# A change to a kernel

A Trainium2 kernel in raw Bass. Each change is traced through the code before it is run; then its result is given, and at the end why.

## The inputs

From the reference program:

~~~python
kernel_name = 'mk_gnn_preln_d4_gnn_r8_2a85a8'
~~~

The reference program's inputs, by name, type and shape:

~~~text
x: float32 [12500, 32]
src: int32 [212500]
dst: int32 [212500]
edge_type_16: int32 [212500]
edge_type_86: int32 [212500]
edge_weight: float32 [212500]
edge_weight1: float32 [212500, 1]
L0_gnn_weight: float32 [8, 32, 32]
L0_gnn_w_comp: float32 [16, 8]
L1_gnn_W: float32 [3, 32, 32]
L1_gnn_b: float32 [32]
L2_gnn_weight: float32 [16, 32, 32]
L2_gnn_w_comp: float32 [86, 16]
L2_gnn_self_loop_weight: float32 [32, 32]
L2_gnn_A1_w: float32 [32, 32]
L2_gnn_A1_b: float32 [32]
L2_gnn_A2_w: float32 [32, 32]
L2_gnn_A2_b: float32 [32]
L2_gnn_rel_emb: float32 [86, 32]
~~~

## The kernel

This version passes the check below. Parts that the changes do not touch are left out, as marked.

~~~python
from contextlib import ExitStack
import numpy as np
import concourse.bass as bass
from concourse import mybir
from concourse.alu_op_type import AluOpType as ALU
F32 = mybir.dt.float32
I32 = mybir.dt.int32
ACT = mybir.ActivationFunctionType
X_AXIS = mybir.AxisListType.X
P = 128
N = 12500
E = 212500
D = 32
R0, B0 = 16, 8
R2, B2 = 86, 16
NT = (N + P - 1) // P
NPAD = NT * P
TAIL = N - (NT - 1) * P
CH = 8
GROUP = CH * P
NG = (E + GROUP - 1) // GROUP
SLOTS = 4
STEPS = NG // SLOTS
PER_SUM = SLOTS + NG
LAST = E - (NG - 1) * GROUP
LP, LC = LAST // CH, LAST % CH
IC = (NG + SLOTS) * CH
WIN = 128
SW = NPAD + WIN
HG = NG // 2
BT = 14
NB = NT // BT
FT = 2 * STEPS
RP = R2 // 2
PAIR = 2 * (D + 1)
ROW2 = PAIR + D
HALF = [(0, 21), (21, 22)]
WB_DMAS = 12
BUILD = [(0, 0, 7), (0, 7, 7), (0, 14, 7), (1, 21, 7), (1, 28, 7), (1, 35, 7), (1, 42, 1)]
NBUILD = len(BUILD)
BANKS = 4
HALF_DONE = [3, NBUILD]
EPS = 1e-5
FAR = -1.0e6
def gnn_kernel(nc, x, src, dst, et16, et86, ew, ew1, w0, comp0, w1, b1, w2, comp2, selfw,
               a1w, a1b, a2w, a2b, rel, out):
    def scratch(name, shape, dt=F32):
        return nc.dram_tensor(name, shape, dt, kind="Internal").ap()
# ... lines 49 to 53 left out
    with ctx:
        def sb(name, shape, dt=F32):
            return ctx.enter_context(nc.sbuf_tensor(name, shape, dt))
        def sem(name):
            return ctx.enter_context(nc.semaphore(name))
# ... lines 59 to 66 left out
        drel = sb("drel", [P, (NG + 1) * CH])
        meta = sb("meta", [1, (NG + 1) * 2], I32)
        whole = sb("whole", [1, NG + 1], I32)
        X = sb("X", [P, NT * D])
        H = sb("H", [P, FT * D])
        O = sb("O", [P, FT * D])
# ... lines 73 to 75 left out
        big = sb("big", [P, SW])
        gbuf = sb("gbuf", [P, SLOTS, CH, ROW2])
        ibuf = sb("ibuf", [P, SLOTS, CH], I32)
        onehot = sb("onehot", [P, CH, WIN])
        prod = sb("prod", [P, CH, WIN])
        cur = sb("cur", [P, CH])
        score = sb("score", [P, CH])
        att = sb("att", [P, CH])
        msg = sb("msg", [P, CH, D])
# ... lines 85 to 88 left out
        ywin = sb("ywin", [D, WIN])
        yw = sb("yw", [WIN, D])
        tbuf = sb("tbuf", [P, 2, HALF[1][1] * ROW2])
        onehots = [onehot, tbuf[:, 0, 0:CH * WIN].rearrange("p (c w) -> p c w", w=WIN)]
        onehot_t = prod
        stage = tbuf[0:36, 0, 0:BT * P]
        t0buf = tbuf[:, 0, 0:2 * R0 * D].rearrange("p (a n) -> p a n", a=2)
# ... lines 96 to 108 left out
        iota = sb("iota", [P, WIN])
# ... lines 110 to 136 left out
        least = [big[0:1, 10752 + 256 * j:10752 + 256 * j + NG + 1] for j in range(2)]
# ... lines 138 to 154 left out
        base = sb("base", [P, 1])
# ... lines 156 to 158 left out
        ps_wide = ctx.enter_context(nc.psum_tensor("ps_wide", [P, 4, 512], F32))
        ps_agg = ctx.enter_context(nc.psum_tensor("ps_agg", [P, 512], F32))
        ps_t = ctx.enter_context(nc.psum_tensor("ps_t", [P, 512], F32))
        ps_z = ctx.enter_context(nc.psum_tensor("ps_z", [P, 512], F32))
        ps_h = ctx.enter_context(nc.psum_tensor("ps_h", [P, 512], F32))
# ... lines 164 to 205 left out
        s_t2 = [sem("table2_stored_0"), sem("table2_stored_1")]
# ... lines 207 to 217 left out
        s_cz = sem("self_product")
        s_free = sem("gather_slot_free")
        s_rows_known = sem("gather_row_numbers_laid_out")
        sums = [{n: sem(f"sum{s}_{n}") for n in ("onehot_ready", "sums_ready", "all_added", "added")[:3 if s == 3 else 4]}
                for s in range(5)]
        for s in range(5):
            sums[s]["gathered"] = [sem(f"sum{s}_gathered_{k}") for k in range(SLOTS)]
        attn, more = [{n: sem(f"attention_{m}_{n}") for n in ("y_window", "turned", "laid_out", "y_own", "scores",
                                                            "tanh", "messages")} for m in ("first", "more")]
        more["onehot_ready"] = sem("attention_more_onehot_ready")
        more["sums_ready"] = sem("attention_more_sums_ready")
        WIDTH = [D, D, D, ROW2, D]
        CHN = [D + 3, D, D, D, D]
        IDX = [idx_a, idx_h, idx_h, idx_a, idx_h]
        TABLE = [table0, nodes[0], nodes[1], table2, nodes[3]]
        X3 = X[:, :].rearrange("p (t c) -> p t c", c=D)
        def cols(t, i, w):
            return t[:, bass.ds(i * (BT * w), BT * w)]
        def by_tile(a, c=D):
            return a.rearrange("p (t c) -> p t c", c=c)
        def over(a, n):
            return a.unsqueeze(2).to_broadcast([P, a.shape[1], n])
        def carry_wait(eng):
            eng.sem_inc(s_carry, 1)
        def each_whole_tile(eng, g, done, step):
            now = eng.value_load(whole[0:1, bass.ds(g + 1, 1)], min_val=0, max_val=NT)
            before = eng.snap(done, min_val=0, max_val=NT)
            with eng.If(now > before):
                with eng.Fori(before, now) as t:
                    step(t)
            eng.reg_mov(done, now)
        def first_then_loop(eng, n):
            yield 0
            with eng.Fori(1, n) as i:
                yield i
        block = ctx.enter_context(nc.Block())
        @block.sync
        def _(sp):
            def edge_array(to, a, done, n=E):
                c0 = (NG - 1) * CH
                sp.dma_start(to[:, 0:c0].rearrange("p (g c) -> p g c", c=CH),
                             a[0:(NG - 1) * GROUP].rearrange("(g p c) -> p g c", p=P, c=CH)).then_inc(done, 16)
                at = (NG - 1) * GROUP
                full, rest = (n - at) // CH, (n - at) % CH
# ... lines 262 to 384 left out
        def _(act):
            def turn_tile(f, t):
                s = tile[f]
                act.wait_ge(s["h_turned"], t + 1)
                nc.scalar.copy(hst[:, :], H[:, bass.ds(t * D, D)]).then_inc(s["h_staged"], 1)
                act.wait_ge(s["h_turned"], t + 2)
                act.wait_ge(s["made"], t + 1)
                nc.scalar.copy(ht[0:D, :], ps_h[0:D, 0:P]).then_inc(s["ht_ready"], 1)
            def roots(n, width):
                return nc.scalar.activation(stat[:, 1:1 + width, :], stat[:, 1:1 + width, :], ACT.Sqrt)
            def lay_out_rows(s):
                q = sums[s]
                for k in range(SLOTS):
                    nc.scalar.copy(ibuf[:, k, :], IDX[s][:, k * CH:(k + 1) * CH]).then_inc(s_rows_known, 1)
                if s == 2:
                    done = act.alloc_register("act_tiles")
                    act.reg_mov(done, 0)
                with act.Fori(0, STEPS) as i:
                    for k in range(SLOTS):
                        act.wait_ge(q["gathered"][k], (i + 1) * (16 * CH))
                        nc.scalar.copy(ibuf[:, k, :], IDX[s][:, bass.ds(i * (SLOTS * CH) + (SLOTS + k) * CH, CH)]
                                       ).then_inc(s_rows_known, 1)
                        if s == 2:
                            each_whole_tile(act, i * SLOTS + k, done, tile_rows)
                    if s == 1:
                        for j in range(2):
                            turn_tile(1, 2 * i + j)
            def y_window(start, ready):
                nc.scalar.copy(ywin[:, :], big[64:64 + D, bass.ds(start, WIN)]).then_inc(ready, 1)
            def lay_out_turned(done):
                nc.scalar.copy(onehot_t[:, :, :].rearrange("p c w -> p (c w)"), wide[:, 0:CH * WIN])
                nc.scalar.copy(yw[:, :], ps_wide[:, 3, 0:D]).then_inc(done, 1)
            def attend():
                q = sums[3]
                for k in range(SLOTS):
                    nc.scalar.copy(ibuf[:, k, :], IDX[3][:, k * CH:(k + 1) * CH]).then_inc(s_rows_known, 1)
                count = act.alloc_register("act_more")
                act.reg_mov(count, 0)
                at = act.alloc_register("act_at")
                start = act.value_load(meta[0:1, 0:1], min_val=0, max_val=N - 1)
                y_window(start, attn["y_window"])
                act.wait_ge(attn["turned"], 1)
                lay_out_turned(attn["laid_out"])
                with act.Fori(0, STEPS) as i:
                    for k in range(SLOTS):
                        g = i * SLOTS + k
                        next_start = act.value_load(meta[0:1, bass.ds(g * 2 + 2, 1)], min_val=0, max_val=N - 1)
                        y_window(next_start, attn["y_window"])
                        act.wait_ge(attn["scores"], g + 1)
                        nc.scalar.activation(att[:, :], score[:, :], ACT.Tanh).then_inc(attn["tanh"], 1)
                        act.wait_ge(q["gathered"][k], (i + 1) * (16 * CH))
                        nc.scalar.copy(ibuf[:, k, :], IDX[3][:, bass.ds(i * (SLOTS * CH) + (SLOTS + k) * CH, CH)]
                                       ).then_inc(s_rows_known, 1)
                        act.wait_ge(attn["turned"], g + 2)
                        carry_wait(act)
                        act.wait_ge(attn["y_own"], g + 1)
                        lay_out_turned(attn["laid_out"])
                        windows = act.value_load(meta[0:1, bass.ds(g * 2 + 1, 1)], min_val=1, max_val=NT)
                        with act.If(windows > 1):
                            first = act.value_load(meta[0:1, bass.ds(g * 2, 1)], min_val=0, max_val=N - 1)
                            act.reg_mov(at, first)
                            with act.Fori(1, windows) as w:
                                act.reg_add(count, count, 1)
                                act.reg_add(at, at, WIN)
                                n = act.snap(count)
                                y_window(act.snap(at, min_val=0, max_val=NPAD), more["y_window"])
                                act.wait_ge(more["turned"], n)
                                lay_out_turned(more["laid_out"])
                                act.wait_ge(more["scores"], n)
                                nc.scalar.activation(att[:, :], score[:, :], ACT.Tanh).then_inc(more["tanh"], 1)
            def tile_rows(t):
                m = tile[2]
                act.wait_ge(s_final, t + 1)
                nc.scalar.copy(sums_t[:, :], big[0:D, bass.ds(t * P, P)]).then_inc(m["staged"], 1)
                act.wait_ge(s_var[2], t + 1)
                nc.scalar.activation(tdev[:, :], tdev[:, :], ACT.Sqrt).then_inc(s_std[2], 1)
                act.wait_ge(m["h_turned"], t + 1)
                nc.scalar.copy(ht[0:D, :], ps_h[0:D, 0:P]).then_inc(m["ht_ready"], 1)
                act.wait_ge(m["made"], t + 1)
                nc.scalar.copy(big[64:64 + D, bass.ds(t * P, P)], ps_t[0:D, 0:P])
                nc.scalar.copy(xh[:, :], ps_t[:, P:P + D])
                act.drain()
                for r, (h, r0, n) in enumerate(BUILD):
                    half0, half_n = HALF[h]
                    rows = tbuf[:, h, 0:half_n * ROW2].rearrange("p (r c) -> p r c", c=ROW2)
                    if r0 == half0:
                        with act.If(t > 0):
                            act.wait_ge(s_t2[h], t * 16)
                            carry_wait(act)
                        nc.scalar.copy(rows[:, :, PAIR:ROW2], xh[:, :].unsqueeze(1).to_broadcast([P, half_n, D]))
                    act.wait_ge(s_round, t * NBUILD + r + 1)
                    nc.scalar.copy(rows[:, r0 - half0:r0 - half0 + n, 0:PAIR],
                                   ps_wide[:, r % BANKS, 0:n * PAIR].rearrange("p (r c) -> p r c", c=PAIR)).then_inc(s_copied, 1)
            def stage_blocks(e, norm=None, width=1):
                act.wait_ge(sums[e]["all_added"], 1)
                s = blk[e]
                for i in first_then_loop(act, NB):
                    if not isinstance(i, int):
                        act.wait_ge(s["turned"], i)
                    nc.scalar.copy(stage[0:CHN[e], :], big[0:CHN[e], bass.ds(i * (BT * P), BT * P)]).then_inc(s["staged"], 1)
                    if e == 3:
                        nc.scalar.copy(cst[:, :], cols(O, i, D)).then_inc(s_cst, 1)
                        act.wait_ge(s_ct, i + 1)
                        act.wait_ge(s["turned"], i + 1)
                        nc.scalar.copy(stage[0:D, :], wide[0:D, 0:BT * P]).then_inc(s_ctc, 1)
                        act.wait_ge(s_cz, i + 1)
                    if norm is not None:
                        act.wait_ge(s_var[norm], i + 1)
                        roots(norm, width).then_inc(s_std[norm], 1)
# ... lines 494 to 497 left out
            nc.scalar.copy(w0f[:, :], ps_z[0:D, :]).then_inc(s_w0c, 1)
            act.wait_ge(tile[0]["h_ready"], 1)
            with act.Fori(0, NT) as t:
                turn_tile(0, t)
# ... lines 502 to 505 left out
            stage_blocks(1)
            act.sem_inc(s_copied, BANKS)
            lay_out_rows(2)
            act.wait_ge(s_idx2, 1)
            attend()
            stage_blocks(3, 3)
            lay_out_rows(4)
            stage_blocks(4)
        @block.tensor
        def _(pe):
            def turn_tile(f, t):
                s = tile[f]
                pe.wait_ge(s["h_staged"], t + 1)
                nc.tensor.transpose(ps_h[0:D, 0:P], hst[:, :], ident[:, :]).then_inc(s["h_turned"], 1)
                pe.wait_ge(s["ht_ready"], t + 1)
            def windows_of_group(s, i, k, count):
                q, g = sums[s], i * SLOTS + k
                windows = pe.value_load(meta[0:1, bass.ds(g * 2 + 1, 1)], min_val=1, max_val=NT)
                with pe.Fori(0, windows) as w:
                    pe.reg_add(count, count, 1)
                    n = pe.snap(count)
                    pe.wait_ge(q["onehot_ready"], n)
                    pe.wait_ge(q["added"], n)
                    for c in range(CH):
                        last = nc.tensor.matmul(ps_agg[0:CHN[s], 0:WIN], gbuf[:, k, c, 0:CHN[s]], onehot[:, c, :],
                                                start=(c == 0), stop=(c == CH - 1))
                    last.then_inc(q["sums_ready"], 1)
            def sum_edges(s):
                count = pe.alloc_register(f"pe_windows_{s}")
                pe.reg_mov(count, 0)
                if s == 2:
                    done = pe.alloc_register("pe_tiles")
                    pe.reg_mov(done, 0)
                with pe.Fori(0, STEPS) as i:
                    for k in range(SLOTS):
                        windows_of_group(s, i, k, count)
                        if s == 2:
                            each_whole_tile(pe, i * SLOTS + k, done, tile_products)
                    if s == 1:
                        for j in range(2):
                            t = 2 * i + j
                            turn_tile(1, t)
                            pe.wait_ge(tile[1]["copied"], t + 1)
                            nc.tensor.matmul(ps_z[:, 0:D], ht[0:D, :], w02[:, :], start=True, stop=False)
                            nc.tensor.matmul(ps_z[:, 0:D], ones[0:1, :], b1_s[:, :], start=False,
                                             stop=True).then_inc(tile[1]["made"], 1)
            def tile_products(t):
                m = tile[2]
                pe.wait_ge(m["staged"], t + 1)
                carry_wait(pe)
                nc.tensor.matmul(ps_z[:, 0:D], sums_t[:, :], w1_s[:, 2, :], start=True, stop=True).then_inc(s_z, 1)
                pe.wait_ge(m["h_staged"], t + 1)
                carry_wait(pe)
                nc.tensor.transpose(ps_h[0:D, 0:P], hst[:, :], ident[:, :]).then_inc(m["h_turned"], 1)
                pe.wait_ge(m["ht_ready"], t + 1)
                carry_wait(pe)
                nc.tensor.matmul(ps_t[0:D, 0:P], a2t[:, :], ht[:, :], start=True, stop=True)
                nc.tensor.matmul(ps_t[:, P:P + D], ht[:, :], a1t[:, :], start=True, stop=True).then_inc(m["made"], 1)
                for r, (h, r0, n) in enumerate(BUILD):
                    pe.wait_ge(s_copied, t * NBUILD + r + 1)
                    nc.tensor.matmul(ps_wide[:, r % BANKS, 0:n * PAIR], ht[:, :],
                                     w2f[:, 2 * r0:2 * (r0 + n), :].rearrange("p r c -> p (r c)"),
                                     start=True, stop=True).then_inc(s_round, 1)
            def turn_onehots(rows):
                for c in range(CH):
                    nc.tensor.transpose(ps_wide[:, c // 4, (c % 4) * P:(c % 4 + 1) * P], rows[:, c, :], ident[:, :])
            def turn_y(done):
                nc.tensor.transpose(ps_wide[:, 3, 0:D], ywin[:, :], ident[0:D, 0:D]).then_inc(done, 1)
            def pick_y(b, done):
                for c in range(CH):
                    last = nc.tensor.matmul(y_own[b][:, c, :], onehot_t[:, c, :], yw[:, :], start=True, stop=True)
                last.then_inc(done, 1)
            def add_messages(b, done):
                for c in range(CH):
                    last = nc.tensor.matmul(ps_agg[0:D, 0:WIN], msg[:, c, :], onehots[b][:, c, :],
                                            start=(c == 0), stop=(c == CH - 1))
                last.then_inc(done, 1)
            def attend():
                q = sums[3]
                count = pe.alloc_register("pe_more")
                pe.reg_mov(count, 0)
                pe.wait_ge(q["onehot_ready"], 1)
                turn_onehots(onehots[0])
                pe.wait_ge(attn["y_window"], 1)
                turn_y(attn["turned"])
                pe.wait_ge(attn["laid_out"], 1)
                pick_y(0, attn["y_own"])
                with pe.Fori(0, STEPS) as i:
                    for k in range(SLOTS):
                        g, b = i * SLOTS + k, k % 2
                        pe.wait_ge(q["onehot_ready"], g + 2)
                        carry_wait(pe)
                        turn_onehots(onehots[1 - b])
                        pe.wait_ge(attn["y_window"], g + 2)
                        carry_wait(pe)
                        turn_y(attn["turned"])
                        pe.wait_ge(attn["messages"], g + 1)
                        add_messages(b, q["sums_ready"])
                        pe.wait_ge(attn["laid_out"], g + 2)
                        carry_wait(pe)
                        pick_y(1 - b, attn["y_own"])
                        windows = pe.value_load(meta[0:1, bass.ds(g * 2 + 1, 1)], min_val=1, max_val=NT)
                        with pe.If(windows > 1):
                            with pe.Fori(1, windows) as w:
                                pe.reg_add(count, count, 1)
                                n = pe.snap(count)
                                pe.wait_ge(more["onehot_ready"], n)
                                carry_wait(pe)
                                turn_onehots(onehots[b])
                                pe.wait_ge(more["y_window"], n)
                                carry_wait(pe)
                                turn_y(more["turned"])
                                pe.wait_ge(more["laid_out"], n)
                                carry_wait(pe)
                                pick_y(b, more["y_own"])
                                pe.wait_ge(more["messages"], n)
                                add_messages(b, more["sums_ready"])
            def turn_blocks(e):
                s = blk[e]
                with pe.Fori(0, NB) as i:
                    pe.wait_ge(s["staged"], i + 1)
                    pe.wait_ge(s["read"], i + 1)
                    carry_wait(pe)
                    for k in range(BT):
                        last = nc.tensor.transpose(turned[:, k, 0:CHN[e]], stage[0:CHN[e], k * P:(k + 1) * P],
                                                   ident[0:CHN[e], 0:CHN[e]])
                    if e == 1:
                        for k in range(BT):
                            last = nc.tensor.matmul(zed[:, k, :], stage[0:D, k * P:(k + 1) * P], w1_s[:, e, :],
                                                    start=True, stop=True)
                    last.then_inc(s["turned"], 1)
                    if e == 3:
                        pe.wait_ge(s_cst, i + 1)
                        for k in range(BT):
                            last = nc.tensor.transpose(wide[0:D, k * P:(k + 1) * P], cst[:, k * D:(k + 1) * D], ident[:, :])
                        last.then_inc(s_ct, 1)
                        pe.wait_ge(s_ctc, i + 1)
                        for k in range(BT):
                            last = nc.tensor.matmul(zed[:, k, :], stage[0:D, k * P:(k + 1) * P], self_s[:, :],
                                                    start=True, stop=True)
                        last.then_inc(s_cz, 1)
            for f in range(2):
                pe.sem_inc(tile[f]["h_turned"], 1)
                pe.sem_inc(tile[f]["made"], 1)
# ... lines 650 to 662 left out
                    nc.tensor.matmul(ps_wide[:, j, :], ht[0:D, :], w0f[:, :], start=True, stop=True).then_inc(tile[0]["made"], 1)
            pe.wait_ge(s_flagp, 1)
            nc.tensor.matmul(ps_agg[0:1, 0:1], flag[:, :], ones[:, 0:1], start=True, stop=True).then_inc(s_flags, 1)
            pe.wait_ge(s_wb, 16 * WB_DMAS)
            pe.wait_ge(tile[0]["copied"], NT)
            for r, o0 in enumerate(range(0, D, 5)):
                if r >= 2:
                    pe.wait_ge(s_w2c, r - 1)
                for o in range(o0, min(o0 + 5, D)):
                    last = nc.tensor.matmul(ps_wide[0:D, r % 2, (o - o0) * R2:(o - o0 + 1) * R2], w2_s[:, :, o],
                                            comp2_s[:, :], start=True, stop=True)
                last.then_inc(s_w2p, 1)
            nc.tensor.matmul(ps_z[0:D + 1, 0:R2], a1[:, :], relt[:, :], start=True, stop=True).then_inc(s_w2p, 1)
            pe.wait_ge(s_meta_r, 32)
            sum_edges(0)
            turn_blocks(0)
            sum_edges(1)
            turn_blocks(1)
            sum_edges(2)
            attend()
            turn_blocks(3)
            sum_edges(4)
            turn_blocks(4)
        @block.vector
        def _(dve):
            V = nc.vector
# ... lines 689 to 705 left out
                dve.drain()
                V.tensor_scalar(hb, hb, 0.0, None, ALU.max)
                dve.drain()
            def sum_edges(s):
                q = sums[s]
                V.memset(big[0:64, 0:SW], 0.0)
                dve.sem_inc(s_free, SLOTS)
                dve.sem_inc(q["added"], 1)
                dve.drain()
                count = dve.alloc_register(f"dve_windows_{s}")
                dve.reg_mov(count, 0)
                at = dve.alloc_register(f"dve_at_{s}")
                if s == 2:
                    done = dve.alloc_register("dve_tiles")
                    dve.reg_mov(done, 0)
                with dve.Fori(0, STEPS) as i:
                    for k in range(SLOTS):
                        g = i * SLOTS + k
                        start = dve.value_load(meta[0:1, bass.ds(g * 2, 1)], min_val=0, max_val=N - 1)
                        windows = dve.value_load(meta[0:1, bass.ds(g * 2 + 1, 1)], min_val=1, max_val=NT)
                        dve.reg_mov(at, start)
                        V.tensor_copy(cur[:, :], drel[:, bass.ds(g * CH, CH)])
                        if s == 4:
                            dve.drain()
                        dve.wait_ge(q["gathered"][k], (i + 1) * (16 * CH))
                        rows = gbuf[:, k, :, 0:D]
                        if s < 3:
                            by = ew1_s if s == 0 else ew_s
                            V.tensor_tensor(rows, rows, by[:, bass.ds(g * CH, CH)].unsqueeze(2).to_broadcast([P, CH, D]), ALU.mult)
                        if s == 0:
                            V.tensor_copy(gbuf[:, k, :, D], ew_s[:, bass.ds(g * CH, CH)])
                            V.tensor_copy(gbuf[:, k, :, D + 2], lsrc[:, bass.ds(g * CH, CH)])
                        if s < 4:
                            dve.drain()
                        else:
                            carry_wait(dve)
                        with dve.Fori(0, windows) as w:
                            dve.reg_add(count, count, 1)
                            n = dve.snap(count)
                            a = dve.snap(at, min_val=0, max_val=NPAD)
                            V.tensor_tensor(onehot[:, :, :], iota[:, :].unsqueeze(1).to_broadcast([P, CH, WIN]),
                                            cur[:, :].unsqueeze(2).to_broadcast([P, CH, WIN]),
                                            ALU.is_equal).then_inc(q["onehot_ready"], 1)
                            dve.drain()
                            V.tensor_scalar(cur[:, :], cur[:, :], float(-WIN), None, ALU.add)
                            dve.drain()
                            dve.wait_ge(q["sums_ready"], n)
                            into = big[0:CHN[s], bass.ds(a, WIN)]
                            V.tensor_tensor(into, into, ps_agg[0:CHN[s], 0:WIN], ALU.add).then_inc(q["added"], 1)
                            dve.reg_add(at, at, WIN)
                        dve.sem_inc(s_free, 1)
                        if s == 2:
                            each_whole_tile(dve, g, done, tile_norm)
                    if s == 1:
                        for j in range(2):
                            t = 2 * i + j
                            dve.wait_ge(tile[1]["made"], t + 2)
                            V.tensor_copy(O[:, bass.ds(t * D, D)], ps_z[:, 0:D]).then_inc(tile[1]["copied"], 1)
                dve.drain()
                if s > 0:
                    dve.sem_inc(q["all_added"], 1)
            def tile_norm(t):
                xt, dt = X[:, bass.ds(t * D, D)], dinv[:, bass.ds(t, 1)].to_broadcast([P, D])
                dve.drain()
# ... lines 770 to 789 left out
                for to, done in ((hst[:, :], tile[2]["h_staged"]), (H[:, bass.ds(t * D, D)], blk[2]["u_ready"])):
                    V.scalar_tensor_tensor(to, tcent[:, :], 0.0, tdev[:, :].to_broadcast([P, D]), ALU.max,
                                           ALU.mult).then_inc(done, 1)
            def compare(rows, targets, done):
                V.tensor_tensor(rows[:, :, :], iota[:, :].unsqueeze(1).to_broadcast([P, CH, WIN]),
                                targets.unsqueeze(2).to_broadcast([P, CH, WIN]), ALU.is_equal).then_inc(done, 1)
            def weigh(k, g, n, m):
                pairs = gbuf[:, k, :, 0:PAIR].rearrange("p c (a d) -> p c a d", a=2)
                pick = par[:, :, bass.ds(g * CH, CH)].rearrange("p a c -> p c a")
                V.tensor_tensor(parts[:, :, D:D + 2], pairs[:, :, :, D], pick, ALU.mult)
                dve.wait_ge(m["y_own"], n)
                V.tensor_tensor(parts[:, :, 0:D], y_own[k % 2], gbuf[:, k, :, PAIR:ROW2], ALU.mult)
                dve.drain()
                V.tensor_reduce(raw[:, :], parts[:, :, :], X_AXIS, ALU.add)
                dve.drain()
                V.tensor_scalar(score[:, :], raw[:, :], float(1.0 / np.sqrt(D)), 0.0, ALU.mult, ALU.max).then_inc(m["scores"], 1)
                dve.wait_ge(m["tanh"], n)
                V.scalar_tensor_tensor(att2[:, :], att[:, :], 0.0, att[:, :], ALU.is_gt, ALU.mult)
                dve.drain()
                V.tensor_tensor(att_p[:, :, :], pick, att2[:, :].unsqueeze(2).to_broadcast([P, CH, 2]), ALU.mult)
                dve.drain()
                V.tensor_tensor(msg2[:, :, :, :], pairs[:, :, :, 0:D],
                                att_p[:, :, :].unsqueeze(3).to_broadcast([P, CH, 2, D]), ALU.mult)
                dve.drain()
                V.tensor_tensor(msg[:, :, :], msg2[:, :, 0, :], msg2[:, :, 1, :], ALU.add).then_inc(m["messages"], 1)
            def attend():
                q = sums[3]
                V.memset(big[0:64, 0:SW], 0.0)
                dve.sem_inc(s_free, SLOTS)
                for h in range(2):
                    dve.wait_ge(s_t2[h], 16 * NT)
                dve.drain()
                compare(onehots[0], drel[:, 0:CH], q["onehot_ready"])
                count = dve.alloc_register("dve_more")
                dve.reg_mov(count, 0)
                at = dve.alloc_register("dve_at")
                with dve.Fori(0, STEPS) as i:
                    for k in range(SLOTS):
                        g, b = i * SLOTS + k, k % 2
                        compare(onehots[1 - b], drel[:, bass.ds(g * CH + CH, CH)], q["onehot_ready"])
                        dve.wait_ge(q["gathered"][k], (i + 1) * (16 * CH))
                        weigh(k, g, g + 1, attn)
                        start = dve.value_load(meta[0:1, bass.ds(g * 2, 1)], min_val=0, max_val=N - 1)
                        windows = dve.value_load(meta[0:1, bass.ds(g * 2 + 1, 1)], min_val=1, max_val=NT)
                        dve.wait_ge(q["sums_ready"], g + 1)
                        into = big[0:D, bass.ds(start, WIN)]
                        V.tensor_tensor(into, into, ps_agg[0:D, 0:WIN], ALU.add)
                        with dve.If(windows > 1):
                            dve.reg_mov(at, start)
                            V.tensor_copy(cur[:, :], drel[:, bass.ds(g * CH, CH)])
                            with dve.Fori(1, windows) as w:
                                dve.reg_add(count, count, 1)
                                dve.reg_add(at, at, WIN)
                                n = dve.snap(count)
                                a = dve.snap(at, min_val=0, max_val=NPAD)
                                dve.drain()
                                V.tensor_scalar(cur[:, :], cur[:, :], float(-WIN), None, ALU.add)
                                dve.drain()
                                compare(onehots[b], cur[:, :], more["onehot_ready"])
                                weigh(k, g, n, more)
                                dve.wait_ge(more["sums_ready"], n)
                                into = big[0:D, bass.ds(a, WIN)]
                                V.tensor_tensor(into, into, ps_agg[0:D, 0:WIN], ALU.add)
                        dve.drain()
                        dve.sem_inc(s_free, 1)
                dve.drain()
                dve.sem_inc(q["all_added"], 1)
# ... lines 857 to 907 left out
                    dve.wait_ge(tile[0]["made"], 2 * i + j + 2)
# ... lines 909 to 925 left out
                            ALU.subtract)
            V.memset(least[0][:, NG:NG + 1], float(NT * P))
            V.tensor_copy(least[0][:, 0:NG], meta[:, 0:2 * NG].rearrange("p (g w) -> p g w", w=2)[:, :, 0])
            at, j = 1, 0
            while at <= NG:
                dve.drain()
                V.tensor_tensor(least[1 - j][:, 0:NG + 1 - at], least[j][:, 0:NG + 1 - at], least[j][:, at:NG + 1], ALU.min)
                V.tensor_copy(least[1 - j][:, NG + 1 - at:NG + 1], least[j][:, NG + 1 - at:NG + 1])
                at, j = 2 * at, 1 - j
            dve.drain()
            V.tensor_copy(whole[:, :], least[j][:, :])
            dve.drain()
            V.tensor_scalar(whole[:, :], whole[:, :], 7, None, ALU.arith_shift_right)
            dve.wait_ge(s_flags, 1)
            V.tensor_scalar(flag_i[:, :], ps_agg[0:1, 0:1], 0.0, None, ALU.is_gt).then_inc(s_flag, 1)
            for r, o0 in enumerate(range(0, D, 5)):
                n = min(5, D - o0)
# ... lines 943 to 989 left out
            dve.sem_inc(sums[0]["all_added"], 1)
# ... lines 991 to 1068 left out
INS = ["x", "src", "dst", "edge_type_16", "edge_type_86", "edge_weight", "edge_weight1", "L0_gnn_weight",
       "L0_gnn_w_comp", "L1_gnn_W", "L1_gnn_b", "L2_gnn_weight", "L2_gnn_w_comp", "L2_gnn_self_loop_weight",
       "L2_gnn_A1_w", "L2_gnn_A1_b", "L2_gnn_A2_w", "L2_gnn_A2_b", "L2_gnn_rel_emb"]
def kernel(**inputs):
# ... lines 1073 to 1076 left out
    for name in INS:
        a = np.ascontiguousarray(inputs[name])
        arrays[f"in_{name}"] = a
        args.append(nc.dram_tensor(f"in_{name}", a.shape, mybir.dt.from_np(a.dtype), kind="ExternalInput").ap())
    out = nc.dram_tensor("out", (N, D), F32, kind="ExternalOutput").ap()
# ... lines 1082 to 1085 left out
~~~

## The check

Each version is built for the chip and then run in the instruction-level simulator with its race detector on. The run must end, and the outputs must be finite and agree with the reference within bounds. A version can fail by a data race, a semaphore race, a deadlock, NaN or inf, wrong values, a read of memory that it has not written, or a refusal by the build. The simulator fills memory that was never written with NaN and refuses most reads of bytes that still belong to an earlier tile.

## Change 1, to the kernel above

~~~diff
--- before.py
+++ after.py
@@ -89,7 +89,8 @@
         ywin = sb("ywin", [D, WIN])
         yw = sb("yw", [WIN, D])
         tbuf = sb("tbuf", [P, 2, HALF[1][1] * ROW2])
-        onehots = [onehot, tbuf[:, 0, 0:CH * WIN].rearrange("p (c w) -> p c w", w=WIN)]
+        onehots = [onehot, prod]
+        onehots3 = [onehot, tbuf[:, 0, 0:CH * WIN].rearrange("p (c w) -> p c w", w=WIN)]
         onehot_t = prod
         stage = tbuf[0:36, 0, 0:BT * P]
         t0buf = tbuf[:, 0, 0:2 * R0 * D].rearrange("p (a n) -> p a n", a=2)
@@ -218,7 +219,11 @@
         s_cz = sem("self_product")
         s_free = sem("gather_slot_free")
         s_rows_known = sem("gather_row_numbers_laid_out")
-        sums = [{n: sem(f"sum{s}_{n}") for n in ("onehot_ready", "sums_ready", "all_added", "added")[:3 if s == 3 else 4]}
+        s_ready = sem("group_weighed_and_compared")
+        s_summed = sem("group_multiplied")
+        s_more_ready = sem("more_windows_compared")
+        s_more_summed = sem("more_windows_multiplied")
+        sums = [{n: sem(f"sum{s}_{n}") for n in ("all_added", "onehot_ready", "sums_ready")[:3 if s == 3 else 1]}
                 for s in range(5)]
         for s in range(5):
             sums[s]["gathered"] = [sem(f"sum{s}_gathered_{k}") for k in range(SLOTS)]
@@ -239,8 +244,9 @@
             return a.unsqueeze(2).to_broadcast([P, a.shape[1], n])
         def carry_wait(eng):
             eng.sem_inc(s_carry, 1)
-        def each_whole_tile(eng, g, done, step):
-            now = eng.value_load(whole[0:1, bass.ds(g + 1, 1)], min_val=0, max_val=NT)
+        def whole_after(eng, g):
+            return eng.value_load(whole[0:1, bass.ds(g + 1, 1)], min_val=0, max_val=NT)
+        def each_whole_tile(eng, now, done, step):
             before = eng.snap(done, min_val=0, max_val=NT)
             with eng.If(now > before):
                 with eng.Fori(before, now) as t:
@@ -405,7 +411,7 @@
                         nc.scalar.copy(ibuf[:, k, :], IDX[s][:, bass.ds(i * (SLOTS * CH) + (SLOTS + k) * CH, CH)]
                                        ).then_inc(s_rows_known, 1)
                         if s == 2:
-                            each_whole_tile(act, i * SLOTS + k, done, tile_rows)
+                            each_whole_tile(act, whole_after(act, i * SLOTS + k), done, tile_copies)
                     if s == 1:
                         for j in range(2):
                             turn_tile(1, 2 * i + j)
@@ -452,15 +458,21 @@
                                 lay_out_turned(more["laid_out"])
                                 act.wait_ge(more["scores"], n)
                                 nc.scalar.activation(att[:, :], score[:, :], ACT.Tanh).then_inc(more["tanh"], 1)
-            def tile_rows(t):
+            tile_before = act.alloc_register("act_tile_before")
+            act.reg_mov(tile_before, 0)
+            def tile_copies(t):
                 m = tile[2]
                 act.wait_ge(s_final, t + 1)
                 nc.scalar.copy(sums_t[:, :], big[0:D, bass.ds(t * P, P)]).then_inc(m["staged"], 1)
                 act.wait_ge(s_var[2], t + 1)
                 nc.scalar.activation(tdev[:, :], tdev[:, :], ACT.Sqrt).then_inc(s_std[2], 1)
+                with act.If(t > 0):
+                    table_rows(act.snap(tile_before, min_val=0, max_val=NT - 2))
                 act.wait_ge(m["h_turned"], t + 1)
                 nc.scalar.copy(ht[0:D, :], ps_h[0:D, 0:P]).then_inc(m["ht_ready"], 1)
-                act.wait_ge(m["made"], t + 1)
+                act.reg_mov(tile_before, t)
+            def table_rows(t):
+                act.wait_ge(tile[2]["made"], t + 1)
                 nc.scalar.copy(big[64:64 + D, bass.ds(t * P, P)], ps_t[0:D, 0:P])
                 nc.scalar.copy(xh[:, :], ps_t[:, P:P + D])
                 act.drain()
@@ -468,9 +480,12 @@
                     half0, half_n = HALF[h]
                     rows = tbuf[:, h, 0:half_n * ROW2].rearrange("p (r c) -> p r c", c=ROW2)
                     if r0 == half0:
-                        with act.If(t > 0):
+                        if isinstance(t, int):
                             act.wait_ge(s_t2[h], t * 16)
-                            carry_wait(act)
+                        else:
+                            with act.If(t > 0):
+                                act.wait_ge(s_t2[h], t * 16)
+                                carry_wait(act)
                         nc.scalar.copy(rows[:, :, PAIR:ROW2], xh[:, :].unsqueeze(1).to_broadcast([P, half_n, D]))
                     act.wait_ge(s_round, t * NBUILD + r + 1)
                     nc.scalar.copy(rows[:, r0 - half0:r0 - half0 + n, 0:PAIR],
@@ -506,6 +521,7 @@
             stage_blocks(1)
             act.sem_inc(s_copied, BANKS)
             lay_out_rows(2)
+            table_rows(NT - 1)
             act.wait_ge(s_idx2, 1)
             attend()
             stage_blocks(3, 3)
@@ -518,29 +534,33 @@
                 pe.wait_ge(s["h_staged"], t + 1)
                 nc.tensor.transpose(ps_h[0:D, 0:P], hst[:, :], ident[:, :]).then_inc(s["h_turned"], 1)
                 pe.wait_ge(s["ht_ready"], t + 1)
-            def windows_of_group(s, i, k, count):
-                q, g = sums[s], i * SLOTS + k
-                windows = pe.value_load(meta[0:1, bass.ds(g * 2 + 1, 1)], min_val=1, max_val=NT)
-                with pe.Fori(0, windows) as w:
-                    pe.reg_add(count, count, 1)
-                    n = pe.snap(count)
-                    pe.wait_ge(q["onehot_ready"], n)
-                    pe.wait_ge(q["added"], n)
-                    for c in range(CH):
-                        last = nc.tensor.matmul(ps_agg[0:CHN[s], 0:WIN], gbuf[:, k, c, 0:CHN[s]], onehot[:, c, :],
-                                                start=(c == 0), stop=(c == CH - 1))
-                    last.then_inc(q["sums_ready"], 1)
+            def add_rows(s, k, b, done):
+                for c in range(CH):
+                    last = nc.tensor.matmul(ps_agg[0:CHN[s], 0:WIN], gbuf[:, k, c, 0:CHN[s]], onehots[b][:, c, :],
+                                            start=(c == 0), stop=(c == CH - 1))
+                last.then_inc(done, 1)
+            more_windows = pe.alloc_register("pe_more_windows")
+            pe.reg_mov(more_windows, 0)
             def sum_edges(s):
-                count = pe.alloc_register(f"pe_windows_{s}")
-                pe.reg_mov(count, 0)
+                base = (s - (s > 3)) * NG
                 if s == 2:
                     done = pe.alloc_register("pe_tiles")
                     pe.reg_mov(done, 0)
                 with pe.Fori(0, STEPS) as i:
                     for k in range(SLOTS):
-                        windows_of_group(s, i, k, count)
+                        g = i * SLOTS + k
+                        windows = pe.value_load(meta[0:1, bass.ds(g * 2 + 1, 1)], min_val=1, max_val=NT)
                         if s == 2:
-                            each_whole_tile(pe, i * SLOTS + k, done, tile_products)
+                            now = whole_after(pe, g)
+                        pe.wait_ge(s_ready, base + g + 1)
+                        add_rows(s, k, k % 2, s_summed)
+                        with pe.If(windows > 1):
+                            with pe.Fori(1, windows) as w:
+                                pe.reg_add(more_windows, more_windows, 1)
+                                pe.wait_ge(s_more_ready, pe.snap(more_windows))
+                                add_rows(s, k, k % 2, s_more_summed)
+                        if s == 2:
+                            each_whole_tile(pe, now, done, tile_products)
                     if s == 1:
                         for j in range(2):
                             t = 2 * i + j
@@ -549,14 +569,21 @@
                             nc.tensor.matmul(ps_z[:, 0:D], ht[0:D, :], w02[:, :], start=True, stop=False)
                             nc.tensor.matmul(ps_z[:, 0:D], ones[0:1, :], b1_s[:, :], start=False,
                                              stop=True).then_inc(tile[1]["made"], 1)
+            tile_before = pe.alloc_register("pe_tile_before")
+            pe.reg_mov(tile_before, 0)
             def tile_products(t):
                 m = tile[2]
                 pe.wait_ge(m["staged"], t + 1)
                 carry_wait(pe)
                 nc.tensor.matmul(ps_z[:, 0:D], sums_t[:, :], w1_s[:, 2, :], start=True, stop=True).then_inc(s_z, 1)
+                with pe.If(t > 0):
+                    table_products(pe.snap(tile_before, min_val=0, max_val=NT - 2))
                 pe.wait_ge(m["h_staged"], t + 1)
                 carry_wait(pe)
                 nc.tensor.transpose(ps_h[0:D, 0:P], hst[:, :], ident[:, :]).then_inc(m["h_turned"], 1)
+                pe.reg_mov(tile_before, t)
+            def table_products(t):
+                m = tile[2]
                 pe.wait_ge(m["ht_ready"], t + 1)
                 carry_wait(pe)
                 nc.tensor.matmul(ps_t[0:D, 0:P], a2t[:, :], ht[:, :], start=True, stop=True)
@@ -577,7 +604,7 @@
                 last.then_inc(done, 1)
             def add_messages(b, done):
                 for c in range(CH):
-                    last = nc.tensor.matmul(ps_agg[0:D, 0:WIN], msg[:, c, :], onehots[b][:, c, :],
+                    last = nc.tensor.matmul(ps_agg[0:D, 0:WIN], msg[:, c, :], onehots3[b][:, c, :],
                                             start=(c == 0), stop=(c == CH - 1))
                 last.then_inc(done, 1)
             def attend():
@@ -585,7 +612,7 @@
                 count = pe.alloc_register("pe_more")
                 pe.reg_mov(count, 0)
                 pe.wait_ge(q["onehot_ready"], 1)
-                turn_onehots(onehots[0])
+                turn_onehots(onehots3[0])
                 pe.wait_ge(attn["y_window"], 1)
                 turn_y(attn["turned"])
                 pe.wait_ge(attn["laid_out"], 1)
@@ -595,7 +622,7 @@
                         g, b = i * SLOTS + k, k % 2
                         pe.wait_ge(q["onehot_ready"], g + 2)
                         carry_wait(pe)
-                        turn_onehots(onehots[1 - b])
+                        turn_onehots(onehots3[1 - b])
                         pe.wait_ge(attn["y_window"], g + 2)
                         carry_wait(pe)
                         turn_y(attn["turned"])
@@ -611,7 +638,7 @@
                                 n = pe.snap(count)
                                 pe.wait_ge(more["onehot_ready"], n)
                                 carry_wait(pe)
-                                turn_onehots(onehots[b])
+                                turn_onehots(onehots3[b])
                                 pe.wait_ge(more["y_window"], n)
                                 carry_wait(pe)
                                 turn_y(more["turned"])
@@ -679,6 +706,7 @@
             sum_edges(1)
             turn_blocks(1)
             sum_edges(2)
+            table_products(NT - 1)
             attend()
             turn_blocks(3)
             sum_edges(4)
@@ -706,27 +734,21 @@
                 dve.drain()
                 V.tensor_scalar(hb, hb, 0.0, None, ALU.max)
                 dve.drain()
+            more_windows = dve.alloc_register("dve_more_windows")
+            dve.reg_mov(more_windows, 0)
+            at = dve.alloc_register("dve_at")
             def sum_edges(s):
-                q = sums[s]
+                q, base = sums[s], (s - (s > 3)) * NG
                 V.memset(big[0:64, 0:SW], 0.0)
                 dve.sem_inc(s_free, SLOTS)
-                dve.sem_inc(q["added"], 1)
-                dve.drain()
-                count = dve.alloc_register(f"dve_windows_{s}")
-                dve.reg_mov(count, 0)
-                at = dve.alloc_register(f"dve_at_{s}")
+                dve.drain()
+                compare(onehots[0], drel[:, 0:CH])
                 if s == 2:
                     done = dve.alloc_register("dve_tiles")
                     dve.reg_mov(done, 0)
                 with dve.Fori(0, STEPS) as i:
                     for k in range(SLOTS):
-                        g = i * SLOTS + k
-                        start = dve.value_load(meta[0:1, bass.ds(g * 2, 1)], min_val=0, max_val=N - 1)
-                        windows = dve.value_load(meta[0:1, bass.ds(g * 2 + 1, 1)], min_val=1, max_val=NT)
-                        dve.reg_mov(at, start)
-                        V.tensor_copy(cur[:, :], drel[:, bass.ds(g * CH, CH)])
-                        if s == 4:
-                            dve.drain()
+                        g, b = i * SLOTS + k, k % 2
                         dve.wait_ge(q["gathered"][k], (i + 1) * (16 * CH))
                         rows = gbuf[:, k, :, 0:D]
                         if s < 3:
@@ -735,27 +757,38 @@
                         if s == 0:
                             V.tensor_copy(gbuf[:, k, :, D], ew_s[:, bass.ds(g * CH, CH)])
                             V.tensor_copy(gbuf[:, k, :, D + 2], lsrc[:, bass.ds(g * CH, CH)])
-                        if s < 4:
+                        if s < 3:
                             dve.drain()
                         else:
                             carry_wait(dve)
-                        with dve.Fori(0, windows) as w:
-                            dve.reg_add(count, count, 1)
-                            n = dve.snap(count)
-                            a = dve.snap(at, min_val=0, max_val=NPAD)
-                            V.tensor_tensor(onehot[:, :, :], iota[:, :].unsqueeze(1).to_broadcast([P, CH, WIN]),
-                                            cur[:, :].unsqueeze(2).to_broadcast([P, CH, WIN]),
-                                            ALU.is_equal).then_inc(q["onehot_ready"], 1)
-                            dve.drain()
-                            V.tensor_scalar(cur[:, :], cur[:, :], float(-WIN), None, ALU.add)
-                            dve.drain()
-                            dve.wait_ge(q["sums_ready"], n)
-                            into = big[0:CHN[s], bass.ds(a, WIN)]
-                            V.tensor_tensor(into, into, ps_agg[0:CHN[s], 0:WIN], ALU.add).then_inc(q["added"], 1)
-                            dve.reg_add(at, at, WIN)
+                        dve.sem_inc(s_ready, 1)
+                        compare(onehots[1 - b], drel[:, bass.ds(g * CH + CH, CH)])
+                        start = dve.value_load(meta[0:1, bass.ds(g * 2, 1)], min_val=0, max_val=N - 1)
+                        windows = dve.value_load(meta[0:1, bass.ds(g * 2 + 1, 1)], min_val=1, max_val=NT)
+                        if s == 2:
+                            now = whole_after(dve, g)
+                        dve.wait_ge(s_summed, base + g + 1)
+                        into = big[0:CHN[s], bass.ds(start, WIN)]
+                        V.tensor_tensor(into, into, ps_agg[0:CHN[s], 0:WIN], ALU.add)
+                        with dve.If(windows > 1):
+                            dve.reg_mov(at, start)
+                            V.tensor_copy(cur[:, :], drel[:, bass.ds(g * CH, CH)])
+                            with dve.Fori(1, windows) as w:
+                                dve.reg_add(more_windows, more_windows, 1)
+                                dve.reg_add(at, at, WIN)
+                                n = dve.snap(more_windows)
+                                a = dve.snap(at, min_val=0, max_val=NPAD)
+                                dve.drain()
+                                V.tensor_scalar(cur[:, :], cur[:, :], float(-WIN), None, ALU.add)
+                                dve.drain()
+                                compare(onehots[b], cur[:, :]).then_inc(s_more_ready, 1)
+                                dve.wait_ge(s_more_summed, n)
+                                into = big[0:CHN[s], bass.ds(a, WIN)]
+                                V.tensor_tensor(into, into, ps_agg[0:CHN[s], 0:WIN], ALU.add)
+                        dve.drain()
                         dve.sem_inc(s_free, 1)
                         if s == 2:
-                            each_whole_tile(dve, g, done, tile_norm)
+                            each_whole_tile(dve, now, done, tile_norm)
                     if s == 1:
                         for j in range(2):
                             t = 2 * i + j
@@ -790,9 +823,9 @@
                 for to, done in ((hst[:, :], tile[2]["h_staged"]), (H[:, bass.ds(t * D, D)], blk[2]["u_ready"])):
                     V.scalar_tensor_tensor(to, tcent[:, :], 0.0, tdev[:, :].to_broadcast([P, D]), ALU.max,
                                            ALU.mult).then_inc(done, 1)
-            def compare(rows, targets, done):
-                V.tensor_tensor(rows[:, :, :], iota[:, :].unsqueeze(1).to_broadcast([P, CH, WIN]),
-                                targets.unsqueeze(2).to_broadcast([P, CH, WIN]), ALU.is_equal).then_inc(done, 1)
+            def compare(rows, targets):
+                return V.tensor_tensor(rows[:, :, :], iota[:, :].unsqueeze(1).to_broadcast([P, CH, WIN]),
+                                       targets.unsqueeze(2).to_broadcast([P, CH, WIN]), ALU.is_equal)
             def weigh(k, g, n, m):
                 pairs = gbuf[:, k, :, 0:PAIR].rearrange("p c (a d) -> p c a d", a=2)
                 pick = par[:, :, bass.ds(g * CH, CH)].rearrange("p a c -> p c a")
@@ -819,14 +852,13 @@
                 for h in range(2):
                     dve.wait_ge(s_t2[h], 16 * NT)
                 dve.drain()
-                compare(onehots[0], drel[:, 0:CH], q["onehot_ready"])
+                compare(onehots3[0], drel[:, 0:CH]).then_inc(q["onehot_ready"], 1)
                 count = dve.alloc_register("dve_more")
                 dve.reg_mov(count, 0)
-                at = dve.alloc_register("dve_at")
                 with dve.Fori(0, STEPS) as i:
                     for k in range(SLOTS):
                         g, b = i * SLOTS + k, k % 2
-                        compare(onehots[1 - b], drel[:, bass.ds(g * CH + CH, CH)], q["onehot_ready"])
+                        compare(onehots3[1 - b], drel[:, bass.ds(g * CH + CH, CH)]).then_inc(q["onehot_ready"], 1)
                         dve.wait_ge(q["gathered"][k], (i + 1) * (16 * CH))
                         weigh(k, g, g + 1, attn)
                         start = dve.value_load(meta[0:1, bass.ds(g * 2, 1)], min_val=0, max_val=N - 1)
@@ -845,7 +877,7 @@
                                 dve.drain()
                                 V.tensor_scalar(cur[:, :], cur[:, :], float(-WIN), None, ALU.add)
                                 dve.drain()
-                                compare(onehots[b], cur[:, :], more["onehot_ready"])
+                                compare(onehots3[b], cur[:, :]).then_inc(more["onehot_ready"], 1)
                                 weigh(k, g, n, more)
                                 dve.wait_ge(more["sums_ready"], n)
                                 into = big[0:D, bass.ds(a, WIN)]
@@ -926,12 +958,12 @@
                             ALU.subtract)
             V.memset(least[0][:, NG:NG + 1], float(NT * P))
             V.tensor_copy(least[0][:, 0:NG], meta[:, 0:2 * NG].rearrange("p (g w) -> p g w", w=2)[:, :, 0])
-            at, j = 1, 0
-            while at <= NG:
-                dve.drain()
-                V.tensor_tensor(least[1 - j][:, 0:NG + 1 - at], least[j][:, 0:NG + 1 - at], least[j][:, at:NG + 1], ALU.min)
-                V.tensor_copy(least[1 - j][:, NG + 1 - at:NG + 1], least[j][:, NG + 1 - at:NG + 1])
-                at, j = 2 * at, 1 - j
+            step, j = 1, 0
+            while step <= NG:
+                dve.drain()
+                V.tensor_tensor(least[1 - j][:, 0:NG + 1 - step], least[j][:, 0:NG + 1 - step], least[j][:, step:NG + 1], ALU.min)
+                V.tensor_copy(least[1 - j][:, NG + 1 - step:NG + 1], least[j][:, NG + 1 - step:NG + 1])
+                step, j = 2 * step, 1 - j
             dve.drain()
             V.tensor_copy(whole[:, :], least[j][:, :])
             dve.drain()
~~~

### Trace

1. Hunks, in order.
- `onehots = [onehot, prod]`; the old pair with `tbuf` becomes `onehots3`.
- Semaphores `s_ready`, `s_summed`, `s_more_ready`, `s_more_summed` are added. `added` goes for every sum, and `onehot_ready`/`sums_ready` remain for sum 3 only.
- `each_whole_tile` takes `now`; `whole_after` loads it.
- ACT: `tile_rows` is split into `tile_copies(t)` and `table_rows(t-1)`, with a last `table_rows(NT - 1)`.
- PE: `add_rows` alternates the buffer, with one main window plus an `If(windows > 1)` loop. `tile_products` is split in the same way, with a last `table_products(NT - 1)`.
- DVE: `compare` of group g+1 is issued after `s_ready` of group g. `cur` is used for extra windows only. The `drain` for `s == 4` is removed, and `s < 4` becomes `s < 3`.
- Attention uses `onehots3`; `compare` returns its instruction. Loop name `at` becomes `step`.

2. Counts. NG = ceil(212500/1024) = 208, STEPS = 52, NT = 98. `base` is 0, 208, 416 and 624 for s = 0, 1, 2, 4. Each such sum increments `s_ready` 208 times and `s_summed` 208 times, so the last PE wait is 624+207+1 = 832, the total. The extra-window registers `more_windows` on PE and DVE both start at 0, advance once per extra window and never reset, matching semaphores that never reset.

3. Does the early compare overwrite a one-hot that PE still reads? At g=0, b=0, DVE writes `onehots[1]` while PE reads `onehots[0]`. At g=1 it writes `onehots[0]`, after `dve.wait_ge(s_summed, base + 1)` of group 0, but group 0 may have had extra windows. Those end with `dve.wait_ge(s_more_summed, n)`. Both readers of the buffer are finished. At g=207 (k=3, b=1) the compare reads columns 208*8 to 209*8 of `drel`, whose width is 209*8, and writes `onehots[0]`. The fill of that last part of `drel` is in lines left out, though attention reads the same columns. The shape closes.

4. Extra windows. `V.tensor_copy(cur...)`, `drain`, subtract, `drain`, `compare(onehots[b], cur).then_inc(s_more_ready, 1)`. The increment rides on the compare, so it means completion. PE overwrites `ps_agg` only after that, and the previous add from `ps_agg` lies before two drains. For the next group PE waits on `s_ready`, which follows the group's final `dve.drain()`. The removed `added` wait is covered.

5. `prod` in new hands. Attention's ACT writes it in `lay_out_turned` and PE reads it in `pick_y`. PE's last `pick_y` precedes `turn_blocks(3)` on its queue, and matmuls complete in program order. The block phase consumes `turned` before sum 4, though the consumer is left out. In the other direction, before attention, ACT's first write follows PE's `turned`, which follows `onehot_ready`, which DVE raises after all of sum 2. No open access is printed.

6. Tile pipeline, t=0. ACT waits `s_final` 1, writes `sums_t`, waits `s_var`, skips table rows, waits `h_turned` 1 and writes `ht`. PE waits `staged` 1, writes `ps_z`, waits `h_staged` 1 and transposes. At t=1, PE runs `ps_z`, then `table_products(0)` on `ht_ready` 1, already given. ACT runs `table_rows(0)` on `made` 1 and `s_round` 1..7. PE's `s_copied` waits 1..7 are met by the 4 initial increments plus ACT's copies. Then PE waits `h_staged` 2, transposes, and ACT copies `ht`. No cycle appears: DVE's `tile_norm` needs `s_z`, which PE gives before the table products. Part of `tile_norm` is left out.

7. Is `ht` overwritten under the products? ACT's copy waits `h_turned` t+1, raised by a transpose after `table_products(t-1)` on PE. Is `ps_t` rewritten under ACT's reads? `table_products(t)` waits `ht_ready` t+1, raised after `table_rows(t-1)`. `hst` is rewritten by DVE at t+1, after `s_z` t+2, behind transpose t. At t=97, `tile_before` is 96 = NT-2, within the bound. The remainders take NT-1 = 97: `s_round` 680..686 of 686, and `s_t2` wait 1552, which the stores of 97 tiles meet. The store loop is left out and is not touched.

8. Does attention collide on `ps_wide` with the last ACT copies? PE waits `q["onehot_ready"]` 1, which DVE raises after `dve.wait_ge(s_t2[h], 16 * NT)`, so the stores have finished and the copies before them. The y window read of `big[64:96]` follows `act.drain()` inside `table_rows(97)`. Closed.

9. Now what stands between a compare and the plain `dve.sem_inc(s_ready, 1)` that publishes it? The Trainium skill's PSUM page says a sequencer instruction's increment is not a completion signal: earlier engine instructions may have been only dispatched. In sums 0, 1 and 2 the line `if s < 3: dve.drain()` lies directly before the increment. For later groups of sum 4, the compare of group g is issued in group g-1 and is followed by that group's end `dve.drain()`.

10. Sum 4, first trip. The order on DVE is:
- `V.memset(big...)`, `sem_inc(s_free)`, `dve.drain()`
- `compare(onehots[0], drel[:, 0:CH])`, with no `then_inc`
- i=0, k=0: `dve.wait_ge(q["gathered"][0], 128)`
- s=4 takes the `else`: `carry_wait(dve)`, a sequencer increment of `s_carry`
- `dve.sem_inc(s_ready, 1)`, bringing it to 625

PE waits `s_ready` 625 and runs `add_rows(4, 0, 0, s_summed)`, reading `onehots[0][:, 0, :]`. The only drain is in front of the compare, none behind it.

11. Does the gather wait order the compare? The gathers depend on `s_free` and `s_rows_known`, neither raised by the compare; `sem_inc(s_free, SLOTS)` is issued before it. So all 128 increments can arrive with the compare still running over 1024 elements per partition. The wait makes the overlap rare in time but draws no edge. The old code had `then_inc(q["onehot_ready"], 1)` on the compare itself, which the change removed for this sum.

12. Remaining places: the `whole_after` loads read data finished before sum 0. `step` avoids rebinding the register `at`. The last compare of each sum is overwritten only by DVE. Semaphore count falls. These do not add a fault.

13. Weighing. The tile pipeline and window counts hold. One pair is unordered on every schedule: DVE's write of `onehot` by sum 4's opening compare against PE's read in that sum's group 0. A happens-before detector should report it. If the detector let a DVE increment follow earlier DVE work, the version would pass, since time separates the two. The forecast is a data race on `onehot` at the start of sum 4.

Verdict before the run: it fails with a data race (chance of passing: 30 in 100).

### Result

The version failed with a data race.

~~~text
RaceCondition: Single-core race (core 0)
READ(onehot) without proper synchronization with prior op WRITE(onehot) which is DVE instruction #6031, but this READ is only synchronized with DVE instructions through #6030.
Prior Instruction I-6783 : DVE TensorTensor out=[dt.float32@onehot_set:[[1024, 128], [1, 1024]]] in=[dt.float32@iota_set:[[128, 128], [0, 8], [1, 128]], dt.float32@drel_set:[[1672, 128], [1, 8], [0, 128]]] op=AluOpType.is_equal 
Current Instruction I-4157 :  PE Matmult wait:S[group_weighed_and_compared]>=R[PE_tmp_4154] out=[dt.float32@ps_agg_set:[[512, 32], [1, 128]]] in=[dt.float32@onehot_set:[[1024, 128], [1, 128]], dt.float32@gbuf_set:[[3136, 128], [1, 32]]] start_tensor_calc=True stop_tensor_calc=False tile_size=(128, 32) tile_position=(0, 0) 
~~~

## Trying a fix

Steps 9 to 11 found this. DVE #6031 is the opening `compare(onehots[0], drel[:, 0:CH])`; the PE matmul waits on `group_weighed_and_compared`, whose plain `sem_inc` covers only work through #6030. A drain behind the compare supplies the completion.

~~~diff
--- before.py
+++ after.py
@@ -744,4 +744,5 @@
                 dve.drain()
                 compare(onehots[0], drel[:, 0:CH])
+                dve.drain()
                 if s == 2:
                     done = dve.alloc_register("dve_tiles")
~~~

The new drain completes the opening compare before the first `dve.sem_inc(s_ready, 1)` of every sum, so PE's read of `onehot` follows the write. Later compares of sum 4 already have the drain at their group's end. No semaphore count and no memory size changes. The remaining risk is a fault later in sum 4 that this one hid, such as on `prod`, since part of the block phase is left out. Chance of passing: 88 in 100.

The patched version passed the check.

The run confirms that the opening compare's missing completion was the only fault the check could see; the patched version was not run on a chip. The patch cures it and keeps the whole change. In sums 0 to 2 the drain is more order than needed, because `if s < 3: dve.drain()` already precedes the increment. No other printed place needs mending.

## Why change 1 failed

The Trainium skill's PSUM page decides the case: a sequencer increment by itself follows dispatch, not completion, and here neither a drain nor a wait on the compare's completion stands between the compare and the increment. The earlier kernel was protected by `.then_inc(q["onehot_ready"], 1)` on the compare itself.

The message does not name the sum. Its 32-column `gbuf` operand excludes sum 0 (35 columns), and the drain under `if s < 3` covers sums 1 and 2.

A chip is exposed too (not run). `s_free` is raised before the drain behind a memset of 12672 columns, so the `gathered` wait may already be met when the compare is issued. PE could then read old one-hot values.

The trace in hindsight. Steps 9 and 10 decided the case by the right route.

Step 11, "The wait makes the overlap rare in time", and step 13, "since time separates the two", are unsupported. `s_free` is raised before the drain that waits for the memset (98*128+128 = 12672 columns), so the gathers can land before the compare starts.

The recounted numbers 832, 625, 128, 680 to 686 and 1552 hold. The result settles step 13's doubt: the checker does not let a bare increment cover earlier DVE work that has neither a drain nor a wait on its completion behind it. Steps 3, 5, 6 and 7 leaned partly on left-out lines; the patched version supports them under the check only. The trace named no second fault, and the run showed none.

To carry over. When a change moves a signal from `then_inc` on a compute instruction to a bare `sem_inc`, check each branch and the first trip for a drain between the last write and the increment, or for a wait there that proves the write's completion; on the first trip, a drain at a loop's end comes too late for a write made before the loop.
